# A change to a kernel

A Trainium2 kernel in Tile for eight cores. Each change is traced through the code before it is run; then its result is given, and at the end why.

## The inputs

From the reference program:

~~~python
kernel_name = 'mk_conv_seq_d2_conv_nchw256_r2_7018dc'
~~~

The reference program's inputs, by name, type and shape, before any split over the cores:

~~~text
x: bfloat16 [4, 128, 32, 32]
L0_conv_W_in1: bfloat16 [512, 128]
L0_conv_conv_w1: bfloat16 [256, 4]
L0_conv_conv_b1: bfloat16 [256]
L0_conv_W_x1: bfloat16 [40, 256]
L0_conv_W_dt1: bfloat16 [256, 8]
L0_conv_b_dt1: bfloat16 [256]
L0_conv_A_log1: bfloat16 [256, 16]
L0_conv_D_skip1: bfloat16 [256]
L0_conv_W_out1: bfloat16 [128, 256]
L0_conv_W_in2: bfloat16 [512, 128]
L0_conv_conv_w2: bfloat16 [256, 4]
L0_conv_conv_b2: bfloat16 [256]
L0_conv_W_x2: bfloat16 [40, 256]
L0_conv_W_dt2: bfloat16 [256, 8]
L0_conv_b_dt2: bfloat16 [256]
L0_conv_A_log2: bfloat16 [256, 16]
L0_conv_D_skip2: bfloat16 [256]
L0_conv_W_out2: bfloat16 [128, 256]
L1_conv_gamma0: bfloat16 [128]
L1_conv_beta0: bfloat16 [128]
L1_conv_w0: bfloat16 [128, 128, 3, 3]
L1_conv_gamma1: bfloat16 [128]
L1_conv_beta1: bfloat16 [128]
L1_conv_w1: bfloat16 [128, 128, 3, 3]
~~~

## The kernel

This version passes the check below.

~~~python
import numpy as np
import ml_dtypes
import concourse.bass as bass
import concourse.tile as tile
from concourse import mybir
from concourse.masks import make_identity
BF = mybir.dt.bfloat16
F32 = mybir.dt.float32
ACT = mybir.ActivationFunctionType
ALU = mybir.AluOpType
G8 = [list(range(8))]
CORES = ("core_a", "core_b", "hbm")
def input_shard_spec():
    return {"x": (None, CORES, None, None)}
def kernel(tc, ins, outs):
    nc = tc.nc
    out = outs[0]
    PSUM = bass.MemoryType.PSUM
    bfnp = ml_dtypes.bfloat16
    rows = np.arange(128)
    mx_np = np.zeros((128, 2, 16, 16), np.float32)
    for r in range(128):
        mx_np[r, (r // 16) % 2, r % 16, :] = 1.0
    mx_np = mx_np.astype(bfnp)
    cm_np = np.zeros((128, 8), np.float32)
    cm_np[rows, rows // 16] = 1.0
    cm_np = cm_np.astype(bfnp)
    gm_np = np.zeros((128, 2, 4, 4, 4), np.float32)
    for lb in range(4):
        gm_np[rows, 0, lb, rows // 32, lb] = 1.0 / 4096.0
        gm_np[rows, 1, lb, rows // 32, lb] = -1.0 / 4096.0
    gm_np = gm_np.reshape(128, 128)
    hm_np = np.zeros((8, 128, 2), np.float32)
    for r in range(8):
        hm_np[r, :, 0] = 0.0 if r % 2 == 0 else 1.0
        hm_np[r, :, 1] = 1.0 if r % 2 == 0 else 0.0
    mx_d = nc.inline_tensor(mx_np.reshape(128, 512), name="mx_c")
    cm_d = nc.inline_tensor(cm_np, name="cm_c")
    gm_d = nc.inline_tensor(gm_np, name="gm_c")
    hm_d = nc.inline_tensor(hm_np, name="hm_c")
    with (
        tc.tile_pool(name="cst", bufs=1) as cst,
        tc.tile_pool(name="wk", bufs=1) as wk,
        tc.tile_pool(name="dr", bufs=1, space=bass.MemoryType.DRAM) as dr,
    ):
        pid_act = nc.scalar.partition_id()
        pid_dve = nc.vector.partition_id()
        ident = cst.tile([128, 128], BF, name="ident")
        make_identity(nc, ident[:])
        xtok = wk.tile([128, 4, 128], BF, name="xtok")
        win = [cst.tile([128, 4, 128], BF, name=f"win{m}") for m in range(2)]
        cw = [cst.tile([128, 2, 4], BF, name=f"cw{m}") for m in range(2)]
        cb = [cst.tile([128, 2], BF, name=f"cb{m}") for m in range(2)]
        wx = [cst.tile([40, 256], BF, name=f"wx{m}") for m in range(2)]
        wdt = [cst.tile([128, 2, 8], BF, name=f"wdt{m}") for m in range(2)]
        bdt = [cst.tile([128, 256], BF, name=f"bdt{m}") for m in range(2)]
        alog = [cst.tile([128, 2, 16], BF, name=f"alog{m}") for m in range(2)]
        dsk = [cst.tile([128, 2], BF, name=f"dsk{m}") for m in range(2)]
        wout = [cst.tile([128, 256], BF, name=f"wout{m}") for m in range(2)]
        cwt = [cst.tile([128, 1152], BF, name=f"cwt{i}") for i in range(2)]
        mx = cst.tile([128, 2, 256], BF, name="mx")
        cmk = cst.tile([128, 8], BF, name="cmk")
        gm = cst.tile([128, 2, 4, 16], F32, name="gm")
        hm = cst.tile([128, 2], F32, name="hm")
        gb = cst.tile([128, 4], BF, name="gb")
        def W(n, m):
            return ins[f"L0_conv_{n}{m + 1}"]
        nc.sync.dma_start(out=xtok[:], in_=ins["x"][:, :, :, :].rearrange("b c (t r) w -> (c t) b (r w)", t=8))
        for m in range(2):
            nc.sync.dma_start(out=cw[m][:], in_=W("conv_w", m)[:, :].rearrange("(p k) j -> p k j", k=2))
            nc.sync.dma_start(out=win[m][:].rearrange("p (h k) c -> p h k c", h=2), in_=W("W_in", m)[:, :].rearrange("(h p k) c -> p h k c", h=2, k=2))
            nc.gpsimd.dma_start(out=alog[m][:], in_=W("A_log", m)[:, :].rearrange("(p k) n -> p k n", k=2))
        for m in range(2):
            nc.sync.dma_start(out=wx[m][:], in_=W("W_x", m)[:, :])
            nc.sync.dma_start(out=wdt[m][:], in_=W("W_dt", m)[:, :].rearrange("(p k) r -> p k r", k=2))
            nc.gpsimd.dma_start(out=cb[m][:], in_=W("conv_b", m)[:].rearrange("(p k) -> p k", k=2))
        for m in range(2):
            nc.gpsimd.memset(bdt[m][:], 0.0)
            nc.sync.dma_start(out=bdt[m][0:1, :], in_=W("b_dt", m)[:].unsqueeze(0))
        nc.sync.dma_start(out=mx[:], in_=mx_d[:, :].rearrange("p (a f) -> p a f", a=2))
        nc.sync.dma_start(out=cmk[:], in_=cm_d[:, :])
        for m in range(2):
            nc.sync.dma_start(out=dsk[m][:], in_=W("D_skip", m)[:].rearrange("(p k) -> p k", k=2))
        for m in range(2):
            nc.sync.dma_start(out=wout[m][:], in_=W("W_out", m)[:, :])
        par = cst.tile([128, 2, 2, 2], F32, name="par")
        aexp = cst.tile([128, 2, 32], F32, name="aexp")
        arep = cst.tile([128, 2, 2, 8, 16], BF, name="arep")
        abc = cst.tile([128, 2, 256], BF, name="abc")
        cwf = cst.tile([128, 2, 8], F32, name="cwf")
        gbf = cst.tile([128, 4], F32, name="gbf")
        onesE = cst.tile([128, 128], F32, name="onesE")
        one1 = cst.tile([128, 128], BF, name="one1")
        xT = wk.tile([128, 560], BF, name="xT")
        xS = wk.tile([128, 4, 128], BF, name="xS")
        xP = wk.tile([128, 4, 2, 8, 8], BF, name="xP")
        xcY = wk.tile([128, 2, 2, 4, 2, 8, 8], BF, name="xcY")
        perm = cst.tile([128, 2, 8, 8], BF, name="perm")
        wcT = cst.tile([128, 2, 2, 4, 128], BF, name="wcT")
        wzT = cst.tile([128, 2, 2, 128], BF, name="wzT")
        wxT = cst.tile([128, 2, 2, 40], BF, name="wxT")
        wxC = cst.tile([128, 2, 2, 8, 16], BF, name="wxC")
        wdtT = cst.tile([8, 2, 2, 128], BF, name="wdtT")
        wdd = cst.tile([128, 2, 2, 2, 128], BF, name="wdd")
        woT = cst.tile([128, 2, 2, 128], BF, name="woT")
        diagD = cst.tile([128, 2, 2, 128], BF, name="diagD")
        diagC = wk.tile([128, 2, 2, 4, 128], BF, name="diagC")
        sgn = cst.tile([128, 2, 1152], BF, name="sgn")
        esum = cst.tile([128, 2], F32, name="esum")
        ejk = cst.tile([128, 128], F32, name="ejk")
        cT = cst.tile([128, 2, 9, 128], BF, name="cT")
        eb = cst.tile([128, 2], F32, name="eb")
        enE = cst.tile([128, 1], F32, name="enE")
        gam1 = cst.tile([128, 1], F32, name="gam1")
        xc = wk.tile([128, 2, 2, 512], BF, name="xc")
        zs = wk.tile([128, 2, 4, 256], BF, name="zs")
        dt = wk.tile([128, 2, 4, 256], BF, name="dt")
        uT = wk.tile([128, 2, 4, 256], BF, name="uT")
        bcT = wk.tile([128, 2, 4, 32], BF, name="bcT")
        bc2 = wk.tile([128, 2, 4, 16], F32, name="bc2")
        cbs = wk.tile([128, 2, 4], F32, name="cbs")
        dcb = wk.tile([128, 2, 4, 128], BF, name="dcb")
        bm = wk.tile([128, 2, 2, 256], BF, name="bm")
        zz = wk.tile([128, 2048], BF, name="zz")
        BM8 = {}
        BD = [dr.tile([1, 128, 2048], BF, name=f"bd{m}") for m in range(2)]
        cm = wk.tile([128, 2, 8, 4, 2, 4, 8], BF, name="cm")
        xs = wk.tile([128, 4, 128], BF, name="xs")
        st = wk.tile([128, 4, 2], F32, name="st")
        sqj = wk.tile([128, 128], F32, name="sqj")
        big = wk.tile([128, 4736], BF, name="big")
        s128 = wk.tile([128, 3], F32, name="s128")
        sall = wk.tile([128, 9, 4], F32, name="sall")
        fall = [wk.tile([128, 8, 256], BF, name=f"fall{i}") for i in range(2)]
        xpad = wk.tile([128, 36, 34], BF, name="xpad")
        ypad = wk.tile([128, 18, 34], BF, name="ypad")
        hmx = cst.tile([128, 2, 2, 32], BF, name="hmx")
        sm = cst.tile([128, 12], F32, name="sm")
        ep0 = cst.tile([16, 3], F32, name="ep0")
        mhalf = cst.tile([128, 1], F32, name="mhalf")
        s16 = cst.tile([16, 3], F32, name="s16")
        bns = cst.tile([128, 2, 6], F32, name="bns")
        sv = cst.tile([128, 4], F32, name="sv")
        sg = cst.tile([128, 4], F32, name="sg")
        hx = cst.tile([128, 2, 2, 32], BF, name="hx")
        hy = cst.tile([128, 2, 32], BF, name="hy")
        res = wk.tile([128, 512], BF, name="res")
        fo = wk.tile([128, 2, 256], BF, name="fo")
        dm = wk.tile([128, 512], BF, name="dm")
        AE = [wk.tile([128, 4, 512], BF, name=f"ae{m}") for m in range(2)]
        man = tc.manual_schedule()
        man.__enter__()
        nc.vector.memset(dm[:], 0.0)
        nc.scalar.activation(ejk[:, 0:1], dm[:, 0:1], ACT.Exp)
        nc.gpsimd.memset(xT[:, 0:48], 0.0)
        nc.gpsimd.memset(one1[:], 0.0)
        nc.gpsimd.memset(one1[0:1, :], 1.0)
        nc.vector.memset(zz[:], 0.0)
        for m in range(2):
            nc.sync.dma_start(out=cm[:, m, :, :, :, :, :].rearrange("p a b c d e -> p (a b c d e)"), in_=zz[:])
            nc.sync.dma_start(out=BD[m][0, :, :], in_=zz[:])
        nc.sync.dma_start(out=gm[:].rearrange("p a b c -> p (a b c)"), in_=gm_d[:, :])
        for i, nm in enumerate(["gamma0", "beta0", "gamma1", "beta1"]):
            nc.sync.dma_start(out=gb[:, i : i + 1], in_=ins["L1_conv_" + nm][:].unsqueeze(1))
        scp = tc.alloc_tile_pool(name="scp", bufs=1)
        AT = {}
        DD = {}
        MODE = ["S", "P"]
        def aload(m, lb, t0=0, t1=8):
            a = scp.tile([128, 8, 512], BF, name=f"a{m}", tag=f"a{m}", bufs=3)
            AT[m, lb] = a
            nc.sync.dma_start(
                out=a[:, t0:t1, :].rearrange("p t f -> p (t f)"),
                in_=DD[m][lb, :, 2 * t0 : 2 * t1, :].rearrange("s a d -> s (a d)").unsqueeze(1).broadcast_to([8, 16, (t1 - t0) * 512]),
            )
        def amul(eng, m, lb, t0, t1):
            a = AT[m, lb][:, t0:t1, :].rearrange("p t (q d) -> p (t q) d", q=2)
            eng.tensor_tensor(a, a, abc[:, m, :].unsqueeze(1).broadcast_to([128, 2 * (t1 - t0), 256]), op=ALU.mult)
        def aexpo(m, lb, t0, t1):
            a = AT[m, lb][:, t0:t1, :]
            nc.scalar.activation(a, a, ACT.Exp)
        def bload(m, lb):
            b8 = scp.tile([128, 8, 256], BF, name=f"bm8{m}", tag=f"bm8{m}", bufs=2)
            BM8[m, lb] = b8
            nc.sync.dma_start(out=b8[:].rearrange("p t f -> p (t f)"), in_=BD[m][0, :, :])
        def bwrite(m, lb):
            bdv = BD[m][:]
            nc.sync.dma_start(
                out=bass.AP(tensor=bdv.tensor, offset=bdv.offset, ap=[[2048 + 16, 128], [1, 16]]),
                in_=bcT[:, m, lb, 0:16],
            )
        def bmask(eng, m, lb):
            eng.tensor_tensor(
                bm[:, m, :, :].rearrange("p a (s n) -> p a s n", n=16),
                bcT[:, m, lb, 0:16].unsqueeze(1).unsqueeze(1).broadcast_to([128, 2, 16, 16]),
                mx[:].rearrange("p a (s n) -> p a s n", n=16),
                op=ALU.mult,
            )
        with tc.tile_pool(name="pf", bufs=1, space=PSUM) as pf:
            def warm(n):
                wu = pf.tile([128, 512], F32, name="wu", tag="x", bufs=4)
                for _ in range(n):
                    nc.tensor.matmul(wu[:], dm[:, 0:128], dm[:], start=True, stop=True)
            def px(m, k):
                p = pf.tile([128, 512], F32, name="px", tag="x", bufs=4)
                for j in range(4):
                    nc.tensor.matmul(p[:], wcT[:, m, k, j, :], xT[:, j * 16 : j * 16 + 512], start=(j == 0), stop=(j == 3))
                nc.scalar.activation(xc[:, m, k, :], p[:], ACT.Silu, bias=par[:, m, 0, k : k + 1])
            def diagc(m):
                nc.vector.tensor_copy(cwf[:, m, :], cw[m][:].rearrange("p k j -> p (k j)"))
                for k in range(2):
                    for j in range(4):
                        if m == 0 and k == 1:
                            nc.scalar.activation(diagC[:, m, k, j, :], ident[:], ACT.Copy, scale=cwf[:, m, k * 4 + j : k * 4 + j + 1])
                        else:
                            nc.vector.tensor_scalar(diagC[:, m, k, j, :], ident[:], cwf[:, m, k * 4 + j : k * 4 + j + 1], None, op0=ALU.mult)
            def pw(m, k):
                p = pf.tile([128, 512], F32, name="pw", tag="w", bufs=2)
                nc.tensor.matmul(p[:], win[m][:, k, :], diagC[:, m, k, :, :].rearrange("p j c -> p (j c)"), start=True, stop=True)
                w = wcT[:, m, k, :, :].rearrange("p j c -> p (j c)")
                if m == 0:
                    nc.scalar.activation(w, p[:], ACT.Copy)
                else:
                    nc.vector.tensor_copy(w, p[:])
            def wdt_t(m):
                ptd = pf.tile([8, 2, 128], BF, name="ptd", tag="tr", bufs=2)
                for k in range(2):
                    nc.tensor.transpose(ptd[:, k, :], wdt[m][:, k, :], ident[:])
                nc.vector.tensor_copy(wdtT[:, m, :, :], ptd[:])
            def wx_t(m):
                ptx = pf.tile([128, 2, 40], BF, name="ptx", tag="tr", bufs=2)
                for k in range(2):
                    nc.tensor.transpose(ptx[:, k, :], wx[m][:, k:256:2], ident[0:40, 0:40])
                nc.vector.tensor_copy(wxT[:, m, :, :], ptx[:])
                nc.vector.tensor_copy(wxC[:, m, :, :, :], wxT[:, m, :, 24:40].unsqueeze(2).broadcast_to([128, 2, 8, 16]))
            def pdd(m):
                p = pf.tile([128, 512], F32, name="pdd", tag="w", bufs=2)
                for k in range(2):
                    nc.tensor.matmul(p[:, k * 256 : (k + 1) * 256], wx[m][0:8, k:256:2], wdtT[:, m, :, :].rearrange("r k d -> r (k d)"), start=True, stop=True)
                nc.vector.tensor_copy(wdd[:, m, :, :, :].rearrange("p a b d -> p (a b d)"), p[:])
            def a_rep(m):
                nc.gpsimd.tensor_scalar(
                    arep[:, m, :, :, :],
                    aexp[:, m, :].rearrange("p (k n) -> p k n", k=2).unsqueeze(2).broadcast_to([128, 2, 8, 16]),
                    -1.0,
                    None,
                    op0=ALU.mult,
                )
            def a_t(m):
                pta = pf.tile([128, 2, 128], BF, name="pta", tag="tr", bufs=2)
                for k in range(2):
                    nc.tensor.transpose(pta[:, k, :], arep[:, m, k, :, :].rearrange("p s n -> p (s n)"), ident[:])
                nc.vector.tensor_copy(abc[:, m, :], pta[:].rearrange("p k d -> p (k d)"))
            def wz_t(m):
                ptz = pf.tile([128, 2, 128], BF, name="ptz", tag="tr", bufs=2)
                for k in range(2):
                    nc.tensor.transpose(ptz[:, k, :], win[m][:, 2 + k, :], ident[:])
                nc.vector.tensor_copy(wzT[:, m, :, :], ptz[:])
            def pz(m, h):
                p = pf.tile([128, 2, 256], F32, name="pz", tag="x", bufs=4)
                for i in range(2):
                    lb = 2 * h + i
                    nc.tensor.matmul(p[:, i, :], xP[:, lb, :, :, :].rearrange("c q t s -> c (q t s)"), wzT[:, m, :, :].rearrange("p k d -> p (k d)"), start=(i == 0), stop=(i == 1), skip_group_check=True)
                nc.scalar.activation(zs[:, m, 2 * h : 2 * h + 2, :], p[:], ACT.Silu)
            def xproj(m):
                pb = pf.tile([128, 4, 32], F32, name="pb", tag="w", bufs=2)
                for lb in range(4):
                    for k in range(2):
                        nc.tensor.matmul(pb[:, lb, :], xc[:, m, k, lb * 128 : (lb + 1) * 128], wxT[:, m, k, 8:40], start=(k == 0), stop=(k == 1))
                nc.vector.tensor_copy(bcT[:, m, :, :], pb[:])
                bwrite(m, 1)
                bload(m, 1)
                bmask(nc.gpsimd, m, 0)
            def cmask(m):
                pr = pf.tile([128, 512], F32, name="pr", tag="w", bufs=2)
                for k in range(2):
                    nc.tensor.matmul(pr[:], wxC[:, m, k, :, :].rearrange("p s n -> p (s n)"), xc[:, m, k, :], start=(k == 0), stop=(k == 1))
                prv = pr[:].rearrange("p (l t q s) -> p l t q s", t=4, q=2, s=8)
                for tp in range(4):
                    nc.vector.tensor_tensor(
                        cm[:, m, :, tp, :, tp, :],
                        prv[:, :, tp, :, :],
                        cmk[:].unsqueeze(1).unsqueeze(1).broadcast_to([128, 8, 2, 8]),
                        op=ALU.mult,
                    )
            def xcy(m):
                for k in range(2):
                    for q in range(2):
                        nc.gpsimd.tensor_copy(
                            xcY[:, m, k, :, q, :, :],
                            xc[:, m, k, :].rearrange("c (a t q s) -> c a t q s", a=4, t=8, q=2)[:, :, :, q, :],
                        )
            def pdt(m, h):
                p = pf.tile([128, 2, 256], F32, name="pdt", tag="x", bufs=4)
                nc.tensor.matmul(
                    p[:].rearrange("p i (k d) -> p i k d", k=2),
                    one1[:],
                    bdt[m][:].rearrange("a (d k) -> a k d", k=2).unsqueeze(1).broadcast_to([128, 2, 2, 128]),
                    start=True,
                    stop=False,
                    skip_group_check=True,
                )
                for i in range(2):
                    lb = 2 * h + i
                    for kk in range(2):
                        nc.tensor.matmul(
                            p[:, i, :],
                            xc[:, m, kk, lb * 128 : (lb + 1) * 128],
                            wdd[:, m, kk, :, :].rearrange("p k d -> p (k d)"),
                            start=False,
                            stop=(i == 1 and kk == 1),
                            skip_group_check=True,
                        )
                nc.scalar.activation(dt[:, m, 2 * h : 2 * h + 2, :], p[:], ACT.Softplus)
                for i in range(2):
                    nc.sync.dma_start(
                        out=DD[m][2 * h + i, :, :, :].rearrange("s a d -> a s d"),
                        in_=dt[:, m, 2 * h + i, :],
                    )
            def umul(m, h, pf=pf, nb=2):
                ptc = pf.tile([128, 2, 2, 128], BF, name="ptc", tag="tr", bufs=nb)
                for i in range(2):
                    for k in range(2):
                        lb = 2 * h + i
                        nc.tensor.transpose(ptc[:, i, k, :], xc[:, m, k, lb * 128 : (lb + 1) * 128], ident[:])
                nc.vector.tensor_tensor(
                    uT[:, m, 2 * h : 2 * h + 2, :],
                    dt[:, m, 2 * h : 2 * h + 2, :],
                    ptc[:].rearrange("p a k d -> p a (k d)"),
                    op=ALU.mult,
                )
            def wo_t(m, pf, nb):
                pto = pf.tile([128, 2, 128], BF, name="pto", tag="tr", bufs=nb)
                for k in range(2):
                    nc.tensor.transpose(pto[:, k, :], wout[m][:, k:256:2], ident[:])
                nc.scalar.activation(woT[:, m, :, :], pto[:], ACT.Copy)
            def early(m, t, pool=pf, tag="x", nb=4):
                pfd = pool.tile([128, 2, 256], F32, name="pfd", tag=tag, bufs=nb)
                j = t // 2
                for q in range(2):
                    nc.tensor.matmul(
                        pfd[:, q, :],
                        mx[32 * j : 32 * j + 32, t % 2, q * 128 : (q + 1) * 128],
                        dt[32 * j : 32 * j + 32, m, 0, :],
                        start=(q == 0),
                        stop=(q == 1),
                        skip_group_check=True,
                    )
                nc.vector.tensor_tensor(
                    AE[m][:, t, :].rearrange("p (q d) -> p q d", q=2),
                    pfd[:],
                    abc[:, m, :].unsqueeze(1).broadcast_to([128, 2, 256]),
                    op=ALU.mult,
                )
            for m in range(2):
                DD[m] = dr.tile([4, 8, 16, 256], BF, name=f"dd{m}")
            warm(5)
            diagc(0)
            for m in range(2):
                nc.scalar.activation(aexp[:, m, :], alog[m][:].rearrange("p k n -> p (k n)"), ACT.Exp)
            pxt = pf.tile([128, 4, 128], BF, name="pxt", tag="tr", bufs=2)
            for b in range(4):
                nc.tensor.transpose(pxt[:, b, :], xtok[:, b, :], ident[:])
            nc.vector.tensor_copy(
                xT[:, 48:560].rearrange("c (l g b) -> c b g l", g=4, b=4),
                pxt[:].rearrange("c b (g l) -> c b g l", g=4),
            )
            for q in range(2):
                nc.gpsimd.tensor_copy(
                    xP[:, :, q, :, :],
                    xT[:, 48:560].rearrange("c (a t q s) -> c a t q s", a=4, t=8, q=2)[:, :, :, q, :],
                )
            nc.vector.tensor_copy(par[:, 0, 0, :], cb[0][:])
            nc.vector.tensor_copy(par[:, 1, 0, :], cb[1][:])
            a_rep(0)
            a_rep(1)
            pw(0, 0)
            pw(0, 1)
            nc.scalar.activation(ejk[:, 0:1], dm[:, 0:1], ACT.Silu)
            warm(1)
            diagc(1)
            pw(1, 0)
            px(0, 0)
            pw(1, 1)
            px(0, 1)
            px(1, 0)
            wz_t(0)
            px(1, 1)
            wz_t(1)
            wdt_t(0)
            wdt_t(1)
            pz(0, 0)
            pz(0, 1)
            wx_t(0)
            wx_t(1)
            pdd(0)
            pdd(1)
            pz(1, 0)
            pz(1, 1)
            xproj(0)
            xproj(1)
            for m in range(2):
                nc.gpsimd.tensor_copy(par[:, m, 1, :], dsk[m][:])
                for k in range(2):
                    nc.gpsimd.tensor_scalar(diagD[:, m, k, :], ident[:], par[:, m, 1, k : k + 1], None, op0=ALU.mult)
            xcy(0)
            xcy(1)
            nc.gpsimd.tensor_copy(perm[:].rearrange("p q t s -> p t q s"), ident[:].rearrange("p (t q s) -> p t q s", t=8, q=2))
            nc.gpsimd.tensor_copy(
                xS[:].rearrange("c a (s t) -> c a t s", t=8),
                xT[:, 48:560].rearrange("c (a t s) -> c a t s", a=4, t=8),
            )
            for m in range(2):
                if MODE[m] == "P":
                    nc.vector.tensor_tensor(bc2[:, m, :, :], bcT[:, m, :, 0:16], bcT[:, m, :, 16:32], op=ALU.mult)
                    nc.vector.tensor_reduce(cbs[:, m, :], bc2[:, m, :, :], axis=mybir.AxisListType.X, op=ALU.add)
            pdt(0, 0)
            aload(0, 0, 4, 8)
            cmask(0)
            pdt(1, 0)
            aload(1, 0, 4, 8)
            cmask(1)
            a_t(0)
            a_t(1)
            pdt(0, 1)
            umul(0, 0)
            umul(1, 0)
            pdt(1, 1)
            nc.scalar.activation(ejk[:, 0:1], dm[:, 0:1], ACT.Exp)
            early(0, 1)
            early(1, 1)
            aload(0, 1)
            aload(1, 1)
        with tc.tile_pool(name="ps", bufs=1, space=PSUM) as ps, tc.tile_pool(name="sc", bufs=1) as sc:
            H = {}
            Y = {}
            BT = {}
            def bmat(m, l, h, last):
                lb, t = l // 8, l % 8
                j = t // 2
                for q in range(2):
                    nc.tensor.matmul(
                        h[:, q * 256 : (q + 1) * 256],
                        BM8[m, lb][:, t, q * 128 : (q + 1) * 128] if lb else bm[32 * j : 32 * j + 32, m, t % 2, q * 128 : (q + 1) * 128],
                        uT[:, m, lb, :] if lb else uT[32 * j : 32 * j + 32, m, lb, :],
                        start=(q == 0),
                        stop=(last and q == 1),
                        skip_group_check=True,
                    )
            def bstep(m, l):
                if l > 31 or (MODE[m] == "P" and l > 30):
                    return
                h = ps.tile([128, 512], F32, name=f"h{m}", tag=f"h{m}", bufs=2)
                if MODE[m] == "P":
                    H[m, l] = h[:]
                    bmat(m, l, h, l == 0)
                else:
                    bmat(m, l, h, True)
                    bt = sc.tile([128, 512], BF, name=f"b{m}", tag=f"b{m}", bufs=8)
                    H[m, l] = bt[:]
                    nc.scalar.activation(bt[:], h[:], ACT.Copy)
            def av(m, l):
                lb, t = l // 8, l % 8
                return AE[m][:, t, :] if l < 4 else AT[m, lb][:, t, :]
            def mstep(m, l):
                a = av(m, l)
                nc.vector.tensor_tensor(a, a, H[m, l - 1], op=ALU.mult)
                if l < 31 and MODE[m] == "P":
                    nc.tensor.matmul(H[m, l], ident[:], a, start=False, stop=True, skip_group_check=True)
            def hstep(m, l):
                if MODE[m] == "S":
                    nc.vector.tensor_tensor(H[m, l], av(m, l), H[m, l], op=ALU.add)
            def ystep(m, l):
                lb, t = l // 8, l % 8
                if MODE[m] == "P":
                    if l == 0:
                        return
                    a = av(m, l)
                else:
                    a = H[m, l]
                for q in range(2):
                    g = 2 * q + t // 4
                    nc.tensor.matmul(
                        Y[lb][32 * g : 32 * g + 32, m, :],
                        cm[:, m, l // 4, t % 4, q, :, :].rearrange("p a s -> p (a s)"),
                        a[:, q * 256 : (q + 1) * 256],
                        start=False,
                        stop=(t == 7 and q == 1),
                        skip_group_check=True,
                        tile_position=(0, 32 * g),
                    )
            def yinit(lb):
                y = ps.tile([128, 2, 256], F32, name="y", tag="y", bufs=2)
                Y[lb] = y
                for m in range(2):
                    for k in range(2):
                        nc.tensor.matmul(y[:, m, k * 128 : (k + 1) * 128], xcY[:, m, k, lb, :, :, :].rearrange("d q t s -> d (q t s)"), diagD[:, m, k, :], start=(m == 0 and k == 0), stop=False, skip_group_check=True)
                    if MODE[m] == "P":
                        nc.tensor.matmul(y[:, m, :], dcb[:, m, lb, :], uT[:, m, lb, :], start=False, stop=False, skip_group_check=True)
            YGS = {}
            def op_gate(lb):
                yg = sc.tile([128, 4, 128], BF, name="yg", tag="yg", bufs=2)
                YGS[lb] = yg
                nc.vector.tensor_tensor(yg[:].rearrange("p (m k) d -> p m (k d)", m=2), Y[lb][:], zs[:, :, lb, :], op=ALU.mult)
            def op_trans(lb):
                pyt = ps.tile([128, 4, 128], BF, name="pyt", tag="tr", bufs=1)
                for i in range(4):
                    nc.tensor.transpose(pyt[:, i, :], YGS[lb][:, i, :], ident[:])
                ygT = sc.tile([128, 4, 128], BF, name="ygT", tag="ygT", bufs=2)
                nc.scalar.activation(
                    ygT[:].rearrange("p i (q s t) -> p (i q) t s", q=2, t=8),
                    pyt[:].rearrange("p i (q t s) -> p (i q) t s", q=2, t=8),
                    ACT.Copy,
                )
                YGS[lb] = ygT
            def op_out(lb):
                po = ps.tile([128, 128], F32, name="po", tag="o", bufs=1)
                nc.tensor.matmul(po[:], xS[:, lb, :], ident[:], start=True, stop=False)
                for i in range(4):
                    nc.tensor.matmul(po[:], YGS[lb][:, i, :], woT[:, i // 2, i % 2, :], start=False, stop=(i == 3))
                nc.scalar.activation(xs[:, lb, :], po[:], ACT.Copy, accum_out=st[:, lb, 0:1])
                incs.append(
                    cc.remote_dma_broadcast_einops(
                        big[lb::4, 64:4160].rearrange("p (b t f) -> p b t f", b=4, t=8),
                        xs[:, lb, :],
                        remote_sem=cc.sems[0],
                        repeat="R (g b t) f -> S (R g) b t f",
                        sizes={"b": 4, "t": 8},
                    )
                )
                nc.scalar.activation(sqj[:], po[:], ACT.Square, accum_out=st[:, lb, 1:2])
            def unit(U):
                r = U % 8
                return r % 2, 1 + U // 8, (r // 2) * 2, (r // 2) * 2 + 2
            def cv_sgn(eng, i, h):
                if h == 0:
                    eng.tensor_scalar(sgn[:, i, :], cwt[i][:], 3.0e38, 1.0, op0=ALU.mult, op1=ALU.min)
                else:
                    eng.tensor_scalar(sgn[:, i, :], sgn[:, i, :], -1.0, None, op0=ALU.max)
            def cv_trans(i, g):
                sv_ = sgn[:, i, :].rearrange("o (i a) -> o a i", a=9)
                pcw = ps.tile([128, 3, 128], BF, name="pcw", tag=f"h{(3 * i + g) % 2}", bufs=2)
                for j in range(3):
                    nc.tensor.transpose(pcw[:, j, :], sv_[:, g * 3 + j, :], ident[:])
                if g == 1:
                    nc.vector.tensor_copy(cT[:, i, g * 3 : g * 3 + 3, :], pcw[:])
                else:
                    nc.scalar.activation(cT[:, i, g * 3 : g * 3 + 3, :], pcw[:], ACT.Copy)
            PEE = {}
            def cv_mean_pe(i):
                sv_ = sgn[:, i, :].rearrange("o (i a) -> o a i", a=9)
                wv_ = cwt[i][:].rearrange("o (i a) -> o a i", a=9)
                pee = ps.tile([128, 128], F32, name="pee", tag=("o", "tr")[i], bufs=1)
                PEE[i] = pee
                for j in range(9):
                    nc.tensor.matmul(pee[:], sv_[:, j, :], wv_[:, j, :], start=(j == 0), stop=(j == 8))
            def cv_mean(i):
                nc.vector.scalar_tensor_tensor(ejk[:], PEE[i][:], 1.0, ident[:], op0=ALU.mult, op1=ALU.mult, accum_out=esum[:, i : i + 1])
            def cv_fin_pe():
                PEE[2] = ps.tile([128, 2], F32, name="pe", tag="o", bufs=1)
                nc.tensor.matmul(PEE[2][:], onesE[:], esum[:], start=True, stop=True)
            def cv_fin():
                nc.vector.tensor_copy(eb[:], PEE[2][:])
                nc.vector.tensor_scalar(enE[:], eb[:, 0:1], eb[:, 0:1], 1.0e-30, op0=ALU.mult, op1=ALU.max)
                nc.vector.reciprocal(enE[:], enE[:])
                nc.vector.tensor_scalar(sall[:, 8, 2:3], enE[:], 8.0e-5, None, op0=ALU.mult)
            dve_x = {l: [] for l in range(40)}
            pe_x = {l: [] for l in range(40)}
            act_x = {l: [] for l in range(40)}
            pool_x = {l: [] for l in range(40)}
            sp_x = {l: [] for l in range(40)}
            for m in range(2):
                dve_x[1 + m].append(lambda m=m: amul(nc.vector, m, 0, 4, 6))
                act_x[2 + m].append(lambda m=m: aexpo(m, 0, 4, 6))
                pool_x[0].append(lambda m=m: amul(nc.gpsimd, m, 0, 6, 8))
                act_x[3 + m].append(lambda m=m: aexpo(m, 0, 6, 8))
            for U in range(24):
                u = unit(U)
                if U % 8 in (2, 5, 7):
                    dve_x[U + 3].append(lambda u=u: amul(nc.vector, *u))
                else:
                    pool_x[max(U - 1, 0)].append(lambda u=u: amul(nc.gpsimd, *u))
                act_x[U + 5].append(lambda u=u: aexpo(*u))
            for lb in range(3):
                l0 = 8 * lb + 8
                dve_x[l0].append(lambda lb=lb: op_gate(lb))
                pe_x[l0 + 1].append(lambda lb=lb: op_trans(lb))
                pe_x[l0 + 3].append(lambda lb=lb: op_out(lb))
                pe_x[l0 - 2].append(lambda lb=lb: yinit(lb + 1))
            for m in range(2):
                sp_x[2].append(lambda m=m: aload(m, 2))
                sp_x[9].append(lambda m=m: aload(m, 3))
                sp_x[1].append(lambda m=m: bwrite(m, 2))
                sp_x[1].append(lambda m=m: bload(m, 2))
                sp_x[16].append(lambda m=m: bwrite(m, 3))
                sp_x[16].append(lambda m=m: bload(m, 3))
                sp_x[5].append(lambda m=m: nc.sync.dma_start(out=cwt[m][:], in_=ins[f"L1_conv_w{m}"][:, :, :, :].rearrange("o i a b -> o (i a b)")))
            for h in range(2):
                pool_x[26 + h].append(lambda h=h: cv_sgn(nc.gpsimd, 0, h))
            pool_x[24].append(lambda: [nc.gpsimd.memset(xpad[:], 0.0), nc.gpsimd.memset(ypad[:], 0.0)])
            def small_prep():
                nc.gpsimd.tensor_copy(gbf[:], gb[:])
                nc.gpsimd.memset(ep0[:], 0.0)
                nc.gpsimd.memset(ep0[:, 1:2], 1e-5)
                nc.gpsimd.memset(mhalf[:], -0.5)
                nc.gpsimd.memset(sall[:, 8, :], 0.0)
                nc.gpsimd.tensor_scalar(gam1[:], gbf[:, 2:3], 8.0**0.5, None, op0=ALU.mult)
                nc.gpsimd.tensor_copy(hmx[:].rearrange("p a b w -> p a (b w)"), hm[:].unsqueeze(2).broadcast_to([128, 2, 64]))
            def hm_load():
                pid_pool = nc.gpsimd.partition_id()
                nc.gpsimd.dma_start(out=hm[:], in_=hm_d[bass.ds(pid_pool, 1), :, :].rearrange("a p f -> (a p) f"))
            pool_x[23].append(hm_load)
            pool_x[25].append(small_prep)
            def dcbs(lb):
                for m in range(2):
                    if MODE[m] == "P":
                        nc.vector.tensor_scalar(dcb[:, m, lb, :], perm[:].rearrange("p q t s -> p (q t s)"), cbs[:, m, lb : lb + 1], None, op0=ALU.mult)
            for m in range(2):
                pe_x[4 + m].append(lambda m=m: umul(m, 1, ps, 1))
                pe_x[6 + m].append(lambda m=m: wo_t(m, ps, 1))
            for lb in range(4):
                dve_x[max(1, 8 * lb - 4)].insert(0, lambda lb=lb: dcbs(lb))
            pe_x[2].insert(0, lambda: yinit(0))
            pe_x[2].append(lambda: [ystep(m, l) for l in range(3) for m in range(2)])
            for m in range(2):
                dve_x[1].insert(m, lambda m=m: early(m, 3, ps, "y", 2))
                act_x[2].insert(m, lambda m=m: nc.scalar.activation(AE[m][:, 3, :], AE[m][:, 3, :], ACT.Exp))
            def run(q, l):
                for f in q[l]:
                    f()
            big_ready = [nc.gpsimd.memset(big[:, 0:64], 0.0), nc.gpsimd.memset(big[:, 4160:4736], 0.0)]
            nc.gpsimd.memset(onesE[:], 1.0 / 147456.0)
            incs = []
            with tc.collective(replica_groups=G8, shared_outs=[big[:], s128[:], sall[:], fall[0][:], fall[1][:]], sems=5) as cc:
                bstep(0, 0)
                for m in range(2):
                    nc.scalar.activation(AE[m][:, 1, :], AE[m][:, 1, :], ACT.Exp)
                bstep(1, 0)
                bstep(0, 1)
                bstep(1, 1)
                for m in range(2):
                    early(m, 2, ps, "y", 2)
                    nc.scalar.activation(AE[m][:, 2, :], AE[m][:, 2, :], ACT.Exp)
                bstep(0, 2)
                bstep(0, 3)
                run(pool_x, 0)
                for l in range(1, 32):
                    mstep(0, l)
                    mstep(1, l)
                    run(act_x, l)
                    hstep(0, l)
                    run(dve_x, l)
                    bstep(1, l + 1)
                    bstep(0, l + 3)
                    if l > 2:
                        for m in range(2):
                            ystep(m, l)
                    run(pe_x, l)
                    run(pool_x, l)
                    run(sp_x, l)
                yg = sc.tile([128, 4, 128], BF, name="yg", tag="yg", bufs=2)
                ygT = sc.tile([128, 4, 128], BF, name="ygT", tag="ygT", bufs=2)
                for m in (1, 0):
                    nc.vector.tensor_tensor(yg[:, 2 * m : 2 * m + 2, :].rearrange("p k d -> p (k d)"), Y[3][:, m, :], zs[:, m, 3, :], op=ALU.mult)
                for m in (1, 0):
                    pyt = ps.tile([128, 2, 128], BF, name="pyt", tag="tr" if m else "o", bufs=1)
                    for k in range(2):
                        nc.tensor.transpose(pyt[:, k, :], yg[:, 2 * m + k, :], ident[:])
                    o_ = ygT[:, 2 * m : 2 * m + 2, :].rearrange("p i (q s t) -> p (i q) t s", q=2, t=8)
                    i_ = pyt[:].rearrange("p i (q t s) -> p (i q) t s", q=2, t=8)
                    if m:
                        nc.scalar.activation(o_, i_, ACT.Copy)
                    else:
                        nc.vector.tensor_copy(o_, i_)
                YGS[3] = ygT
                op_out(3)
                pst = ps.tile([16, 3], F32, name="pst", tag="y", bufs=2)
                for lb in range(3):
                    nc.tensor.matmul(pst[:, 0:2], gm[:, 0, lb, :], st[:, lb, :], start=(lb == 0), stop=False, skip_group_check=True)
                    nc.tensor.matmul(pst[:, 2:3], gm[:, 1, lb, :], st[:, lb, 0:1], start=False, stop=False, skip_group_check=True)
                cv_trans(0, 0)
                cv_trans(0, 1)
                nc.tensor.matmul(pst[:, 0:2], gm[:, 0, 3, :], st[:, 3, :], start=False, stop=False, skip_group_check=True)
                nc.tensor.matmul(pst[:, 2:3], gm[:, 1, 3, :], st[:, 3, 0:1], start=False, stop=True, skip_group_check=True)
                nc.vector.tensor_tensor(s16[:], pst[:], ep0[:], op=ALU.add)
                inc1 = cc.remote_dma_broadcast_einops(s128[:], s16[:], remote_sem=cc.sems[1], repeat="R p f -> S (R p) f")
                cc.wait_inc(cc.sems[0], sum(incs), acquire=[big[:]])
                cc.wait_inc(cc.sems[1], inc1, acquire=[s128[:]])
                for h in range(2):
                    cv_sgn(nc.vector, 1, h)
                cv_trans(0, 2)
                cv_mean_pe(0)
                for g in range(3):
                    cv_trans(1, g)
                cv_mean_pe(1)
                def warm2(n):
                    wu = ps.tile([128, 512], F32, name="wu", tag="y", bufs=2)
                    for _ in range(n):
                        nc.tensor.matmul(wu[:], dm[:, 0:128], dm[:], start=True, stop=True)
                warm2(4)
                nc.vector.tensor_copy(res[:], big[:, bass.ds(pid_dve * 512 + 64, 512)])
                nc.vector.scalar_tensor_tensor(sm[:, 0:1], s128[:, 2:3], s128[:, 0:1], s128[:, 1:2], op0=ALU.mult, op1=ALU.add)
                nc.gpsimd.tensor_tensor(sm[:, 1:2], sm[:, 0:1], mhalf[:], op=ALU.pow)
                nc.vector.tensor_tensor(sm[:, 2:3], s128[:, 2:3], gbf[:, 0:1], op=ALU.mult)
                nc.vector.tensor_tensor(sm[:, 3:4], sm[:, 1:2], gbf[:, 0:1], op=ALU.mult)
                nc.vector.scalar_tensor_tensor(sm[:, 4:5], sm[:, 2:3], sm[:, 1:2], gbf[:, 1:2], op0=ALU.mult, op1=ALU.add)
                sc0, bi0 = sm[:, 3:4], sm[:, 4:5]
                for r0, r1 in ((2, 13), (13, 18)):
                    nc.scalar.activation(
                        xpad[:, r0:r1, 1:33],
                        big[:, bass.ds(pid_act * 512 + 32 * r0, 32 * (r1 - r0))].rearrange("p (r w) -> p r w", w=32),
                        ACT.Relu,
                        bias=bi0,
                        scale=sc0,
                    )
                halo = big[:, bass.ds(pid_dve * 512, 1152)].rearrange("p (g r w) -> p g r w", g=2, w=32)[:, :, 0:2, :]
                nc.vector.tensor_scalar(hx[:], halo, sc0, bi0, op0=ALU.mult, op1=ALU.add)
                for g in range(2):
                    nc.vector.scalar_tensor_tensor(xpad[:, 18 * g : 18 * g + 2, 1:33], hx[:, g, :, :], 0.0, hmx[:, g, :, :], op0=ALU.max, op1=ALU.mult)
                cv_mean(0)
                cv_mean(1)
                pc1 = []
                for i, (r0, r1) in enumerate(((0, 10), (10, 16))):
                    p = ps.tile([128, r1 - r0, 32], F32, name="pc1", tag="h0", bufs=2)
                    pc1.append(p)
                    for j in range(9):
                        dy, dx = j // 3, j % 3
                        nc.tensor.matmul(p[:], cT[:, 0, j, :], xpad[:, r0 + 1 + dy : r1 + 1 + dy, dx : dx + 32], start=(j == 0), stop=(j == 8))
                    nc.vector.bn_stats(bns[:, i, :], p[:].rearrange("p r w -> p (r w)"))
                cv_fin_pe()
                pch = ps.tile([128, 2, 32], F32, name="pch", tag="h1", bufs=2)
                for j in range(9):
                    dy, dx = j // 3, j % 3
                    nc.tensor.matmul(pch[:], cT[:, 0, j, :], xpad[:, dy : dy + 18 : 17, dx : dx + 32], start=(j == 0), stop=(j == 8))
                nc.vector.bn_aggr(sv[:, 0:2], bns[:])
                nc.vector.scalar_tensor_tensor(sv[:, 2:3], sv[:, 0:1], sv[:, 0:1], sv[:, 1:2], op0=ALU.mult, op1=ALU.add)
                nc.vector.tensor_scalar(sv[:, 3:4], sv[:, 0:1], -0.125, None, op0=ALU.mult)
                inc2 = cc.remote_dma_broadcast_einops(sall[:, 0:8, :], sv[:], remote_sem=cc.sems[2], repeat="R p f -> S p R f")
                cc.wait_inc(cc.sems[2], inc2, acquire=[sall[:]])
                cv_fin()
                warm2(12)
                nc.vector.tensor_reduce(sg[:], sall[:].rearrange("p r f -> p f r"), axis=mybir.AxisListType.X, op=ALU.add)
                nc.vector.scalar_tensor_tensor(sm[:, 6:7], sg[:, 0:1], sg[:, 3:4], sg[:, 2:3], op0=ALU.mult, op1=ALU.add)
                nc.gpsimd.tensor_tensor(sm[:, 7:8], sm[:, 6:7], mhalf[:], op=ALU.pow)
                nc.vector.tensor_tensor(sm[:, 8:9], sg[:, 3:4], gam1[:], op=ALU.mult)
                nc.vector.tensor_tensor(sm[:, 9:10], sm[:, 7:8], gam1[:], op=ALU.mult)
                nc.vector.scalar_tensor_tensor(sm[:, 10:11], sm[:, 8:9], sm[:, 7:8], gbf[:, 3:4], op0=ALU.mult, op1=ALU.add)
                sc1, bi1 = sm[:, 9:10], sm[:, 10:11]
                for i, (r0, r1) in enumerate(((1, 11), (11, 17))):
                    nc.scalar.activation(ypad[:, r0:r1, 1:33], pc1[i][:], ACT.Relu, bias=bi1, scale=sc1)
                nc.vector.tensor_scalar(hy[:], pch[:], sc1, bi1, op0=ALU.mult, op1=ALU.add)
                nc.vector.scalar_tensor_tensor(ypad[:, 0:18:17, 1:33], hy[:], 0.0, hmx[:, :, 0, :], op0=ALU.max, op1=ALU.mult)
                for h in range(2):
                    pc2 = ps.tile([128, 8, 32], F32, name="pc2", tag="h1", bufs=2)
                    for j in range(9):
                        dy, dx = j // 3, j % 3
                        nc.tensor.matmul(pc2[:], cT[:, 1, j, :], ypad[:, 8 * h + dy : 8 * h + dy + 8, dx : dx + 32], start=(j == 0), stop=(j == 8))
                    nc.vector.scalar_tensor_tensor(fo[:, h, :], pc2[:].rearrange("p r w -> p (r w)"), eb[:, 1:2], res[:, 256 * h : 256 * h + 256], op0=ALU.mult, op1=ALU.add)
                    inc3 = cc.remote_dma_broadcast_einops(fall[h][:], fo[:, h, :], remote_sem=cc.sems[3 + h], repeat="R p f -> S p R f")
                ov = out[:, :, :, :].rearrange("b c (a h r) w -> h a c b (r w)", a=2, h=2)
                for h in range(2):
                    cc.wait_inc(cc.sems[3 + h], inc3, acquire=[fall[h][:]])
                    for a in range(2):
                        (nc.scalar if a else nc.sync).dma_start(out=ov[h, a], in_=fall[h][:, a::2, :])
        man.__exit__(None, None, None)
        scp.release()
~~~

## The check

Each version is built for the chip and then run in the instruction-level simulator with its race detector on. The run must end, and the outputs must be finite and agree with the reference within bounds. A version can fail by a data race, a semaphore race, a deadlock, NaN or inf, wrong values, a read of memory that it has not written, or a refusal by the build. The simulator fills memory that was never written with NaN and refuses most reads of bytes that still belong to an earlier tile. Tile gives a tile its slot at its first write; tiles of one tag take their slots in the order in which the code first writes them, while other ready work may be reordered; a deadlock over slots is found when the kernel is built. The race detector takes semaphore waits and drains, with what follows from them, as order. Queue order serves between TensorE's matmuls and transposes, except in the row-tile case below; on another engine it does not order a compute instruction's write after an earlier compute instruction's read, whatever the distance. It also counts as data races, when nothing orders them, two engines on one PSUM bank and 32-partition quadrant, reads included; two matmuls from different row tiles of one tiling mode into one bank and quadrant; and two Pool instructions in which different Q7 cores both read or both write the same 16 partitions, the cores being counted from each operand's start partition. A wait on an engine's compute instruction covers its earlier compute instructions. Most reads of SBUF or PSUM bytes last written under another tensor's name are refused, padding included.

## Change 1, to the kernel above

~~~diff
--- before.py
+++ after.py
@@ -151,6 +151,8 @@
         man = tc.manual_schedule()
         man.__enter__()
         nc.vector.memset(dm[:], 0.0)
+        nc.vector.tensor_copy(ejk[:, 2:3], dm[:, bass.ds(pid_dve, 1)])
+        nc.scalar.activation(ejk[:, 1:2], dm[:, bass.ds(pid_act, 1)], ACT.Copy)
         nc.scalar.activation(ejk[:, 0:1], dm[:, 0:1], ACT.Exp)
         nc.gpsimd.memset(xT[:, 0:48], 0.0)
         nc.gpsimd.memset(one1[:], 0.0)
@@ -690,15 +692,12 @@
                     cv_sgn(nc.vector, 1, h)
                 cv_trans(0, 2)
                 cv_mean_pe(0)
-                for g in range(3):
-                    cv_trans(1, g)
                 cv_mean_pe(1)
                 def warm2(n):
                     wu = ps.tile([128, 512], F32, name="wu", tag="y", bufs=2)
                     for _ in range(n):
                         nc.tensor.matmul(wu[:], dm[:, 0:128], dm[:], start=True, stop=True)
                 warm2(4)
-                nc.vector.tensor_copy(res[:], big[:, bass.ds(pid_dve * 512 + 64, 512)])
                 nc.vector.scalar_tensor_tensor(sm[:, 0:1], s128[:, 2:3], s128[:, 0:1], s128[:, 1:2], op0=ALU.mult, op1=ALU.add)
                 nc.gpsimd.tensor_tensor(sm[:, 1:2], sm[:, 0:1], mhalf[:], op=ALU.pow)
                 nc.vector.tensor_tensor(sm[:, 2:3], s128[:, 2:3], gbf[:, 0:1], op=ALU.mult)
@@ -717,6 +716,7 @@
                 nc.vector.tensor_scalar(hx[:], halo, sc0, bi0, op0=ALU.mult, op1=ALU.add)
                 for g in range(2):
                     nc.vector.scalar_tensor_tensor(xpad[:, 18 * g : 18 * g + 2, 1:33], hx[:, g, :, :], 0.0, hmx[:, g, :, :], op0=ALU.max, op1=ALU.mult)
+                nc.vector.tensor_copy(res[:], big[:, bass.ds(pid_dve * 512 + 64, 512)])
                 cv_mean(0)
                 cv_mean(1)
                 pc1 = []
@@ -738,7 +738,9 @@
                 inc2 = cc.remote_dma_broadcast_einops(sall[:, 0:8, :], sv[:], remote_sem=cc.sems[2], repeat="R p f -> S p R f")
                 cc.wait_inc(cc.sems[2], inc2, acquire=[sall[:]])
                 cv_fin()
-                warm2(12)
+                for g in range(3):
+                    cv_trans(1, g)
+                warm2(8)
                 nc.vector.tensor_reduce(sg[:], sall[:].rearrange("p r f -> p f r"), axis=mybir.AxisListType.X, op=ALU.add)
                 nc.vector.scalar_tensor_tensor(sm[:, 6:7], sg[:, 0:1], sg[:, 3:4], sg[:, 2:3], op0=ALU.mult, op1=ALU.add)
                 nc.gpsimd.tensor_tensor(sm[:, 7:8], sm[:, 6:7], mhalf[:], op=ALU.pow)
~~~

### Trace

1. The hunks in order.
 - Prologue: two additions, `ejk[:, 2:3]` from `dm[:, bass.ds(pid_dve, 1)]` on VectorE and `ejk[:, 1:2]` from `dm[:, bass.ds(pid_act, 1)]` on ScalarE.
 - Tail: `cv_trans(1, g)` for g = 0..2 leaves its place before `cv_mean_pe(1)`. It touches PSUM tags h1, h0, h1, reads `sgn[:, 1]` and writes `cT[:, 1]`.
 - Tail: the `res` copy from `big` leaves its place after `warm2(4)`.
 - After the `xpad` halo: the `res` copy reappears.
 - After `cv_fin()`: `cv_trans(1, g)` reappears, and `warm2(12)` becomes `warm2(8)` (tag y).

2. The prologue reads. Is `dm` written first, and is the index inside it? `nc.vector.memset(dm[:], 0.0)` fills all 512 columns under that name, and a core number of 0..7 selects one column. The operands are SBUF, bf16 in and fp32 out, one element per partition, element-aligned. The VectorE read follows a VectorE write, and the Trainium skill warns that the pipeline drain does not make such a read safe without a semaphore; Tile tracks RAW on tile accesses and emits that wait, and does the same for ScalarE. `ejk` columns 0, 1 and 2 are distinct, and `cv_mean` later overwrites all of `ejk` as a tracked WAW. This closes.

3. The moved `res` copy. Who writes those bytes of `big`? Remote DMAs do, acquired by `cc.wait_inc(cc.sems[0], sum(incs), acquire=[big[:]])`, still ahead of the new place. The highest column is 7·512 + 64 + 512 = 4160, inside 4736. The first reader of `res` is the final `scalar_tensor_tensor` into `fo`, still later. No write to `big` comes between. This closes.

4. `cv_mean_pe(1)` without the transposes ahead. It reads `sgn[:, 1]` and `cwt[1]`; `cv_sgn(nc.vector, 1, h)` stands just above. Its tile has tag "tr", bufs=1; the earlier holder `pyt` (m=1) is consumed by the ScalarE copy into `ygT`. It does not need `cT`. This closes.

5. The moved transposes and their slots. `tag=f"h{(3 * i + g) % 2}"` with i = 1 gives g=0: 3 % 2 = h1; g=1: 4 % 2 = h0; g=2: 5 % 2 = h1. Each tag has bufs=2. Which tiles hold them at the new place?
 - h0: `pc1` is made twice, both `tag="h0", bufs=2`, for rows (0,10) and (10,16), and kept in the list `pc1`.
 - h1: `pch`, one slot of two.

6. When do the two h0 tiles end? `bn_stats` reads them, but their last reader is `nc.scalar.activation(ypad[:, r0:r1, 1:33], pc1[i][:], ACT.Relu, bias=bi1, scale=sc1)`. That line comes after the moved loop. So at g=1 both h0 slots are in use, and the first write of `pcw` must wait for the first of these activations.

7. Can that activation run without the transposes? Its operands are `sc1, bi1 = sm[:, 9:10], sm[:, 10:11]`, from the VectorE chain starting at `nc.vector.tensor_reduce(sg[:], ...)`. In code order that chain stands behind the loop, and for g=1 the evacuation is `nc.vector.tensor_copy(cT[:, i, g * 3 : g * 3 + 3, :], pcw[:])`, on VectorE. VectorE is strict FIFO. The cycle is:
 - the VectorE copy of g=1 waits for the TensorE transposes into `pcw`;
 - those transposes wait for an h0 slot, so for the ScalarE read of `pc1[0]`;
 - that read waits for `sc1`, made by VectorE instructions queued behind the copy.

8. Could reordering break the cycle? `man = tc.manual_schedule()` is open until after the tail, so the written order is the queue order on its name; its implementation is not printed. ScalarE is also blocked: the g=2 evacuation, `nc.scalar.activation(cT..., pcw[:], ACT.Copy)`, is queued ahead of the `ypad` activation and needs transposes queued on TensorE behind the blocked g=1 ones. That is a second cycle through the same slot. In the earlier version the three transposes preceded `pc1`, and their h0 slot was freed by the copy alone.

9. The h1 side. g=0 takes the slot beside `pch`, and its ScalarE evacuation frees it. g=2 could reuse that slot, so h1 alone would not block unless slots rotate strictly; `pch` is read later by `hy`.

10. `warm2(8)` uses tag y, whose earlier holders `pst` and the first `wu` are finished. Fewer matmuls change no data.

11. Weighing: the prologue and the `res` move are sound. The h0 tag needs a third slot while both are held by `pc1`, and the release depends on work queued behind the waiter. That holds on every run in the written order, and slot deadlocks are found at build. The forecast is a deadlock at `cv_trans(1, 1)`.

Verdict before the run: it deadlocks (chance of passing: 4 in 100).

### Result

The version deadlocked.

~~~text
concourse.bass_interp.DeadlockException: Deadlock detected!
Tile pcw_1382 (needed by I-1383, InstMatmult from kernel.py::546) is waiting for a slot of tag 'h0' of pool 'ps' (bufs=2); all of that tag's slots are held by pc1_1334, pc1_1345.
If the tiles on a line above must be live at the same time, raise bufs= for their tag or give some of them another tag.
Core 0, ins I-1384, InstMatmult from kernel.py::546 deadlocked waiting for instruction I-1383, InstMatmult from kernel.py::546 to start in instruction I-1384
Core 0, ins I-1385, InstMatmult from kernel.py::546 deadlocked waiting for instruction I-1383, InstMatmult from kernel.py::546 to start in instruction I-1385
Core 0, ins I-1386, InstTensorCopy from kernel.py::548 deadlocked waiting for instruction I-1385, InstMatmult from kernel.py::546 to complete in instruction I-1386
Core 0, ins I-1386, InstTensorCopy from kernel.py::548 deadlocked waiting for instruction I-1384, InstMatmult from kernel.py::546 to complete in instruction I-1386
Core 0, ins I-1390, InstMatmult from kernel.py::546 deadlocked waiting for instruction I-1388, InstMatmult fro
~~~

## Trying a fix

Steps 6 and 7 found it: `pcw_1382`, needed by I-1383, is the g=1 tile of `cv_trans(1, g)`, and `pc1_1334` and `pc1_1345` hold both h0 slots. The repair must supply slots freed by earlier work; at that place `tr` and `o` have them.

~~~diff
--- before.py
+++ after.py
@@ -542,5 +542,5 @@
             def cv_trans(i, g):
                 sv_ = sgn[:, i, :].rearrange("o (i a) -> o a i", a=9)
-                pcw = ps.tile([128, 3, 128], BF, name="pcw", tag=f"h{(3 * i + g) % 2}", bufs=2)
+                pcw = ps.tile([128, 3, 128], BF, name="pcw", tag=("tr", "o")[g % 2] if i else f"h{g % 2}", bufs=1 if i else 2)
                 for j in range(3):
                     nc.tensor.transpose(pcw[:, j, :], sv_[:, g * 3 + j, :], ident[:])
~~~

Tag `tr` was last held by `PEE[1]`, read in `cv_mean(1)`; tag `o` by `PEE[2]`, whose copy into `eb` opens `cv_fin()`. Both reads are queued ahead of the transposes. The g=2 tile waits only for the g=0 ScalarE copy. No bank is added: 2+2+2+1+1 makes 8, and each 768-byte tile fits one. The remaining risk is a second fault in the moved lines that the deadlock hid, which the dependences do not suggest. Chance of passing: 92 in 100.

The patched version passed the check.

The patched version passed, not run on a chip. The run confirms that slots freed by earlier work end the deadlock; it does not test how h1 would behave. The patch cures the fault and keeps the whole change. Tag `tr` has one slot, so g=2 reuses it and waits for the g=0 copy; on h1 at that place `pch` also left only one slot free. Tag `y`, with two slots and finished holders, was another place.

## Why change 1 failed

The deciding rule comes from the message and the stated check: a tile takes its slot at its first write and must wait while live tiles hold all slots of its tag. Under `manual_schedule` this slot is freed only by work behind the waiter. Before the change the loop stood ahead of the first write of `pc1`, so no tile with a late reader stood in its way.

On a chip. The build stops while the instructions are being ordered, so no program exists and nothing reaches a chip.

The trace in hindsight. The forecast was right. Steps 6 and 7 decided it, and they hold.

The result settles the doubt in step 8 whether reordering could free the slot: it did not. The second cycle named there, through the g=2 evacuation on ScalarE, hangs on the same slot and is not a separate fault; the printed part of the message does not confirm it.

Whether h1 would block by itself, left open in step 9, stays open. The printed message does not name that tag, and the patched version takes the moved transposes of g=0 and g=2 off it.

To carry over. When a block that allocates tiles of a shared tag is moved under a manual schedule, work out each tile's tag and list which live tiles hold its slots at the new place. Where they hold all of them, check for each new tile that a slot comes free without work that is queued behind an instruction waiting for that tile.
